# Fourier-layer tokenizer, linear-attention mixer and a thirty-step feed-forward iteration

A Trainium2 kernel in raw Bass, and a series of changes to it. Each change is traced through the code, then its result is given.

`build_tokenizer` runs four Fourier layers: the tensor engine does the transforms, mode products and pointwise sums in PSUM, the scalar and vector engines copy them out and apply batch norm and Gelu, and the tokens go to `hcat` in DRAM. `build_mixer` loads those tokens into `HT` in six groups and runs a normalization, linear attention with an exponential feature map, and a two-layer projection with a residual. Thirty iterations of a gated feed-forward step follow, each split into four parts that rotate over the eight PSUM banks. Every engine has its own instruction stream inside a block, and hand-placed semaphores order them: in the mixer, loads count in steps of 16 on `s_ht` and `s_in`, memsets count on `s_z`, and most hand-offs between engines have a counter of their own.

## The inputs

The reference program's inputs, by name, type and shape:

~~~text
x: float32 [32, 64, 64, 3]
txt: float32 [32, 128, 64]
L0_tok_fc0_w: float32 [3, 64]
L0_tok_fc0_b: float32 [64]
L0_tok_w1r: float32 [4, 64, 64, 16, 16]
L0_tok_w1i: float32 [4, 64, 64, 16, 16]
L0_tok_w2r: float32 [4, 64, 64, 16, 16]
L0_tok_w2i: float32 [4, 64, 64, 16, 16]
L0_tok_pw_w: float32 [4, 64, 64]
L0_tok_pw_b: float32 [4, 64]
L0_tok_gamma: float32 [4, 64]
L0_tok_beta: float32 [4, 64]
L0_tok_fc1_w: float32 [64, 128]
L0_tok_fc1_b: float32 [128]
L0_tok_fc2_w: float32 [128, 1]
L0_tok_fc2_b: float32 [1]
L0_attn_Wq: float32 [64, 64]
L0_attn_Wk: float32 [64, 64]
L0_attn_Wv: float32 [64, 64]
L0_attn_Wm: float32 [64, 64]
L0_attn_W1: float32 [128, 128]
L0_attn_W2: float32 [128, 64]
L0_attn_g1: float32 [64]
L0_attn_b1: float32 [64]
L0_attn_g2: float32 [64]
L0_attn_b2: float32 [64]
L0_ffn_ln_w: float32 [64]
L0_ffn_ln_b: float32 [64]
L0_ffn_W: float32 [64, 64]
L0_ffn_b: float32 [64]
~~~

## The kernel

This version passes the check below. Parts that the changes do not touch are left out, as marked.

~~~python
import numpy as np
B, H, W, C, LAYERS = 32, 64, 64, 64, 4
MODES = 16
KX, KY = 2 * MODES, MODES
NQ = 8
NK = 8
XP = 768
CH = 1024
HID = 128
TXT = 128
EPS = 1e-5
RSQRT_SEED = 0x5F3759DF
def first(L):
    return isinstance(L, int) and L == 0
def build_tokenizer(nc, t, hcat):
    import concourse.bass as bass
    from concourse import mybir
    from contextlib import ExitStack
    F32, I32, BF16 = mybir.dt.float32, mybir.dt.int32, mybir.dt.bfloat16
    ALU, ACT = mybir.AluOpType, mybir.ActivationFunctionType
    ds = bass.ds
    xparts = nc.dram_tensor("x_parts", [4, 16, 3, 8, XP], BF16, kind="Internal").ap()
    ydram = nc.dram_tensor("y_scratch", [NQ * NK, 128, CH], F32, kind="Internal").ap()
    with ExitStack() as ctx:
        def sb(name, shape, dt=F32):
            return ctx.enter_context(nc.sbuf_tensor(name, shape, dt))
        def sem(name):
            return ctx.enter_context(nc.semaphore(name))
        XY = sb("modes", [128, KX * KY * B])
        WM = sb("mode_weights", [128, 2, 4096])
        ARENA = sb("arena", [128, 16384])
        YC = sb("y_in", [128, 4, CH])
# ... lines 33 to 37 left out
        ID = sb("c_identity", [128, 128])
        AV = sb("c_average", [128, 128])
        PW = sb("pointwise_w", [128, 128])
# ... lines 41 to 45 left out
        PRM = sb("layer_params", [128, 3])
# ... lines 47 to 50 left out
        BN = sb("bn_stats", [128, 128, 6])
        MV = sb("bn_small", [128, 16])
        SS = sb("bn_scale_shift", [128, 2])
        XT = [ARENA[:, i * 8192:(i + 1) * 8192] for i in range(2)]
        XC = [ARENA[:, i * 4096:(i + 1) * 4096].rearrange("p (m f b) -> p m f b", f=2, b=B) for i in range(2)]
        YQ = [ARENA[:, i * 2048:(i + 1) * 2048] for i in range(2)]
        T3 = ARENA[:, 4096:6144]
        S4 = [ARENA[:, 8192 + i * 4096:8192 + (i + 1) * 4096] for i in range(2)]
        YO = [X1[:, i * CH:(i + 1) * CH] for i in range(4)]
        G = [ARENA[:, i * CH:(i + 1) * CH] for i in range(4)]
        TO = ARENA[0:32, 8192:8704]
        XS = [XY[:, i * 4 * XP:(i + 1) * 4 * XP] for i in range(2)]
        XPT = XY[:, 8 * XP:14 * XP].bitcast(BF16).rearrange("p (j a c) -> p j a c", j=4, a=3)
        XIN = [WM[:, 1, i * CH:(i + 1) * CH].bitcast(BF16) for i in range(2)]
        PS = [ctx.enter_context(nc.psum_tensor(f"ps{i}", [128, 1024], F32)) for i in range(4)]
# ... lines 66 to 84 left out
        HC_CREDIT = 1
        s_xt = sem("chunk_transposed")
        XT_CREDIT = 4
# ... lines 88 to 100 left out
        MX_CREDIT = 4
        s_mxe = sem("mode_products_read")
        MXE_CREDIT = 4
# ... lines 104 to 113 left out
        Y_CREDIT = 16
        s_ye = sem("y_read")
        YE_CREDIT = 2
        s_bn = sem("bn_stats_done")
        BN_CREDIT = 4
        s_st = [sem(f"chunk_stored{i}") for i in range(4)]
        ST_CREDIT = 16
# ... lines 121 to 129 left out
        TO_CREDIT = 2
        s_ts = sem("tokens_stored")
        TS_CREDIT = 128
        s_txt = sem("text_copied")
        block = ctx.enter_context(nc.Block())
        NCONST = 31
        SMALL = 22
        def loaded(L, phase, q, k):
            return 16 * (L * 32 + (phase - 1) * 16 + q * 2 + k // 4 + 1)
        def s2_bank(L, g):
            return psB[0 if first(L) else g]
        @block.sync
        def _(eng):
# ... lines 143 to 164 left out
            def images(quads):
                with quads as q:
                    for m in range(4):
                        eng.wait_ge(s_f0, q * NK + 2 * m + 2)
                        for a in range(3):
                            eng.dma_start(XIN[m % 2][32 * a:32 * a + 18, :].rearrange("r (n c) -> r n c", n=2),
                                          xchunks[ds(q * NK + 2 * m, 2)].rearrange("n r c -> r n c"))\
                               .then_inc(s_xin[m % 2], 16)
            def load(q, k):
                eng.dma_start(YC[:, k % 4, :], ydram[q * NK + k]).then_inc(s_yl[k % 4], 16)
            def passes(free, base, per, store=None, between=None):
# ... lines 176 to 178 left out
                def quad(q, last):
                    for k in range(NK):
                        if not (last and k >= 4):
                            eng.wait_ge(free, base + per * (q * NK + k + 1))
                            load(q + (k + 4) // NK, (k + 4) % NK)
                        if store is not None:
                            store(q, k)
                with eng.Fori(0, NQ - 1 if between is None else NQ - 3) as q:
                    quad(q, False)
                if between is not None:
                    for n in range(2):
                        between(n)
                        quad(NQ - 3 + n, False)
                quad(NQ - 1, True)
            def next_pass(L):
                for k in range(4):
                    eng.wait_ge(s_y, Y_CREDIT + L * 64 - 3 + k)
                    eng.wait_ge(s_st[k], ST_CREDIT + L * 256 - 240)
                    load(0, k)
            def mode_weights(L, c):
                for u in range(2):
                    eng.wait_ge(s_mx, L * 16 + 2 * c + u + 1)
                    eng.dma_start(WM[:, c % 2, u * 2048:(u + 1) * 2048],
                                  t["modew"][L * 8 + c, :, u * 2048:(u + 1) * 2048]).then_inc(s_wl[c % 2][u], 16)
# ... lines 203 to 232 left out
                def store(q, k):
                    eng.wait_ge(s_ye, YE_CREDIT + L * 64 + q * NK + k + 1)
                    eng.dma_start(ydram[q * NK + k], YO[k % 4]).then_inc(s_st[k % 4], 16)
# ... lines 236 to 239 left out
            next_pass(LAYERS)
            hv = hcat.rearrange("(q z bp) s w -> q z bp s w", z=2, bp=2)
            def store_tokens(q, k):
                if k < NK - 1:
# ... lines 244 to 252 left out
            def last_stored(n):
                for k in range(4):
                    eng.wait_ge(s_st[k], ST_CREDIT + LAYERS * 256)
# ... lines 256 to 258 left out
        def _(eng):
            eng.memset(PW[:, :], 0.0).then_inc(s_zero, 1)
            eng.memset(FC0[:, :], 0.0).then_inc(s_zero, 1)
            eng.memset(FC1[:, :, :], 0.0).then_inc(s_zero, 1)
            eng.memset(FC2P[:, :], 0.0).then_inc(s_zero, 1)
            eng.memset(WM[:, 1, 0:2 * CH], 0.0).then_inc(s_zero, 1)
            eng.dma_start(hcat[:, H:H + TXT, :], t["txt"]).then_inc(s_txt, 16)
            eng.wait_ge(s_txt, 16)
        @block.tensor
        def _(pe):
# ... lines 269 to 273 left out
            def fc0(q, k):
                pe.wait_ge(s_xin[k // 2 % 2], 48 * (q * 2 + k // 4 + 1))
                pe.wait_ge(s_hc, HC_CREDIT + q * NK + k)
                for half in range(2):
                    at = (k % 2) * CH + half * 512
                    last = pe.matmul(ps0[:, half * 512:half * 512 + 512], FC0S[:, :],
                                     XIN[k // 2 % 2][:, at:at + 512], start=True, stop=True)
                last.then_inc(s_f0, 1)
# ... lines 282 to 284 left out
            s4s = [x.rearrange("p (m r) -> p m r", r=32) for x in S4]
            def forward(L, q, i, images=False):
                pe.wait_ge(s_xt, XT_CREDIT + L * 64 + (q + 1) * NK)
                for g in range(4):
# ... lines 289 to 320 left out
            def turn(L, q, i, g):
                Q = L * NQ + q
# ... lines 323 to 329 left out
            def rows(L, q, g):
                Q = L * NQ + q
                if g == 0:
                    pe.wait_ge(s_t3e, T3E_CREDIT + (Q + 1) * 4)
                pe.wait_ge(s_s3e, Q * 8 + g + 1)
                pe.matmul(psS[g % 2], C3[:, g // 4, :], t3s[:, (g % 4) * 16:(g % 4) * 16 + 16, :, :],
                          start=True, stop=True).then_inc(s_s3, 1)
            def sums(L, q, i, k):
                Q = L * NQ + q
# ... lines 339 to 342 left out
                for half in range(2):
                    at = half * 512
                    pe.matmul(psY[k % 2][:, at:at + 512], PW[:, :], YC[:, k % 4, at:at + 512], start=True, stop=False)
                    for j in range(2):
                        last = pe.matmul(psY[k % 2][:, at + j * 256:at + j * 256 + 256],
                                         s4s[i][:, :, k * 4 + half * 2 + j], C4[:, :], start=False, stop=(j == 1))
                last.then_inc(s_y, 1)
            def inverse(L, q, i, prepare, finish):
# ... lines 351 to 358 left out
            def layer(L):
# ... lines 360 to 374 left out
                pe.wait_ge(s_pwl, 32 * (L + 1))
                inverse(L, 0, 0, True, False)
                with pe.Fori(0, 3) as h:
                    inverse(L, h * 2 + 1, 1, True, True)
                    inverse(L, h * 2 + 2, 0, True, True)
                inverse(L, 7, 1, True, True)
                inverse(L, 8, 0, False, True)
                pe.wait_ge(s_sm, L * SMALL + 1)
                pe.matmul(psT[0][:, 0:1], AV[:, :], MV[:, 0:1], start=True, stop=True).then_inc(s_av, 1)
# ... lines 384 to 414 left out
        def _(act):
# ... lines 416 to 423 left out
            def activate(L, phase, q, k):
# ... lines 425 to 436 left out
                else:
                    act.activation(YC[:, k % 4, :], YC[:, k % 4, :], ACT.Gelu, bias=SS[:, 1:2],
                                   scale=SS[:, 0:1]).then_inc(s_hc, 1)
            def read_s1(L, q, ahead=False):
                for g in range(4):
                    if ahead:
# ... lines 443 to 450 left out
            def high(L, c, i, u):
                act.wait_ge(s_mx, L * 16 + c * 2 + u + 1)
                act.activation(XC[i][64:128, u * 32:u * 32 + 32, 1, :], xyb[0:64, ds(c * 64 + u * 32, 32), :],
                               ACT.Copy).then_inc(s_xhi, 1)
            def read_modes(L, c, i, u):
                act.wait_ge(s_mx, MX_CREDIT + L * 16 + c * 2 + u + 1)
                act.activation(XY[:, ds(c * 2048 + u * 1024, 1024)], PS[i * 2 + u][:, :], ACT.Copy).then_inc(s_mxe, 1)
            def read_turned(L, q, g):
                Q = L * NQ + q
                act.wait_ge(s_t3, T3_CREDIT + Q * 4 + g + 1)
                if g == 0:
                    act.wait_ge(s_s3, Q * 8 + 1)
                act.activation(T3[:, g * 512:g * 512 + 512], psT[g % 2], ACT.Copy).then_inc(s_t3e, 1)
            def read_sum(L, q, k):
                n = L * 64 + q * NK + k
                act.wait_ge(s_y, Y_CREDIT + n + 1)
                act.wait_ge(s_st[k % 4], 16 * (L * 16 + q * 2 + k // 4) + 16)
                act.wait_ge(s_bn, n + 1)
                act.activation(YO[k % 4], psY[k % 2][:, :], ACT.Identity, bias=PRM[:, 2:3]).then_inc(s_ye, 1)
            def inverse(L, q, prepare, finish, ends):
                for k in range(NK):
                    if finish and not (ends and k == NK - 1):
                        activate(L, 1, q - 1 + (k + 1) // NK, (k + 1) % NK)
                    if finish:
                        read_sum(L, q - 1, k)
                    if prepare and k < 4:
                        read_turned(L, q, k)
            def layer(L):
# ... lines 479 to 500 left out
                act.wait_ge(s_prm, 32 * (L + 1))
                inverse(L, 0, True, False, False)
                activate(L, 1, 0, 0)
                with act.Fori(1, NQ) as q:
                    inverse(L, q, True, True, False)
                inverse(L, NQ, False, True, True)
            layer(0)
            with act.Fori(1, LAYERS) as L:
                layer(L)
            def hidden(q, k):
                for bp in range(2):
                    n = q * 16 + k * 2 + bp
                    act.wait_ge(s_f1, n + 1)
                    act.wait_ge(s_f2, n + 1)
                    act.activation(G[(k % 2) * 2 + bp], psA[bp][:, :], ACT.Gelu, bias=FC1B[:, 0:1]).then_inc(s_f1e, 1)
# ... lines 516 to 526 left out
        def _(dve):
# ... lines 528 to 530 left out
                def do(instruction, n):
                    instruction.then_inc(done, 1)
                    if n < 4:
                        dve.wait_ge(done, base + n)
# ... lines 535 to 551 left out
            def transposes(L, q, i):
                for k in range(NK):
                    dve.wait_ge(s_hc, HC_CREDIT + L * 128 + q * NK + k + 1)
                    if k == 0:
                        dve.wait_ge(s_s1, (L * NQ + q) * 4 + 4)
                    dve.transpose(XT[i][:, k * CH:k * CH + CH], YC[:, k % 4, :]).then_inc(s_xt, 1)
            def read_s2(L, q):
                for g in range(2):
                    dve.wait_ge(s_s2, S2_CREDIT + (L * NQ + q) * 2 + g + 1)
                    for bp in range(2):
                        src = s2_bank(L, g)[bp * 64:bp * 64 + 64, :].rearrange("p (ky ri z kx) -> p ri ky z kx", ky=8, ri=2, z=2)
                        for ri in range(2):
                            dve.tensor_copy(xo[ri * 64:ri * 64 + 64, q, bp, g * 8:g * 8 + 8, :, :],
                                            src[:, ri, :, :, :]).then_inc(s_s2e, 1)
            def forms(L, c, i):
                for u in range(2):
                    m = ds(c * 64 + u * 32, 32)
                    dve.wait_ge(s_s2e, S2E_CREDIT + L * 64 + 64)
                    dve.wait_ge(s_mx, L * 16 + c * 2 + u + 1)
                    dve.tensor_copy(XC[i][:, u * 32:u * 32 + 32, 0, :], xyb[:, m, :]).then_inc(s_xa, 1)
                    dve.tensor_scalar(XC[i][0:64, u * 32:u * 32 + 32, 1, :], xyb[64:128, m, :], -1.0, None,
                                      ALU.mult).then_inc(s_xlo, 1)
            yv = XY[:, :].rearrange("p (kx kyp ri b) -> p kyp b kx ri", kx=KX, kyp=8, ri=2)
            yqv = [y.rearrange("p (kyp b kx ri) -> p kyp b kx ri", kyp=8, b=4, kx=KX) for y in YQ]
            def stage(L, q, i):
                dve.wait_ge(s_mxe, MXE_CREDIT + L * 16 + 16)
                dve.wait_ge(s_t3, (L * NQ + q) * 4 + 4)
                for ri in range(2):
                    dve.tensor_copy(yqv[i][:, :, :, :, ri], yv[:, :, ds(q * 4, 4), :, ri]).then_inc(s_yq, 1)
            def read_rows(L, q, i, g):
                Q = L * NQ + q
                dve.wait_ge(s_s3, S3_CREDIT + Q * 8 + g + 1)
                if g == 0:
                    dve.wait_ge(s_y, Q * 8 + 8)
                dve.transpose(S4[i][:, g * 512:g * 512 + 512], psS[g % 2]).then_inc(s_s3e, 1)
            def stats(L, q, k):
                n = L * 64 + q * NK + k
                dve.wait_ge(s_ye, YE_CREDIT + n + 1)
                dve.bn_stats(BN[:, ds(q * 16 + k * 2, 1), :].rearrange("p a s -> p (a s)"), YO[k % 4][:, 0:512])
                dve.bn_stats(BN[:, ds(q * 16 + k * 2 + 1, 1), :].rearrange("p a s -> p (a s)"),
                             YO[k % 4][:, 512:1024]).then_inc(s_bn, 1)
# ... lines 593 to 604 left out
                def step(instruction):
                    instruction.then_inc(s_sm, 1)
                    steps[0] += 1
                    dve.wait_ge(s_sm, base + steps[0])
                def col(i):
                    return MV[:, i:i + 1]
# ... lines 611 to 634 left out
            def layer(L):
# ... lines 636 to 649 left out
                stage(L, 0, 0)
                inverse(L, 0, 0, True, False)
                with dve.Fori(0, 3) as h:
                    inverse(L, h * 2 + 1, 1, True, True)
                    inverse(L, h * 2 + 2, 0, True, True)
                inverse(L, 7, 1, True, True, following=False)
                inverse(L, 8, 0, False, True)
                scale_shift(L)
            layer(0)
# ... lines 659 to 667 left out
def build_mixer(nc, t, hcat, out):
# ... lines 669 to 672 left out
    ALU, ACT, AX = mybir.AluOpType, mybir.ActivationFunctionType, mybir.AxisListType
    L = H + TXT
    NT = B * L // 128
    NP = NT // 2
    NG = 6
    ITERS = 30
    ATT_EPS = 1e-6
    with ExitStack() as ctx:
        def sb(name, shape, dt=F32):
            return ctx.enter_context(nc.sbuf_tensor(name, shape, dt))
        def sem(name):
            return ctx.enter_context(nc.semaphore(name))
        HT = sb("tokens", [128, NT, C])
        XN = sb("tokens_normed", [128, NT, C])
        XNT = sb("tokens_normed_t", [128, NP, 128])
        QT = sb("queries_t", [128, NP, 128])
        KE = sb("keys", [128, NT, C])
        VE = sb("values", [128, NT, C + 1])
        VH = sb("values_halved", [128, 2, NT // 3, C + 1])
        KVM = sb("key_value", [128, B, 2, 128])
        MS = sb("message", [128, NT, C])
        MT = sb("message_t", [128, NP, 128])
        D = sb("centered", [128, NT, C])
        E = sb("work", [128, NT, C])
        HIDT = sb("hidden_t", [128, 2, NP, 128])
        ST = sb("row_stats", [128, 8, NT])
        WQ = sb("w_q", [128, 128])
        WKV = sb("w_kv", [128, 256])
        WMB = sb("w_m", [128, 128])
        W1X = sb("w_1_x", [128, 2, 128])
        W1M = sb("w_1_m", [128, 2, 128])
        W2 = sb("w_2", [128, C])
        GB = sb("gains", [128, 5, C])
        ID = sb("c_identity2", [128, 128])
        MASK = sb("c_heads", [128, 2, C])
        HALF = sb("c_halves", [128, 2])
        CEN = sb("c_center", [128, 128])
        WF = sb("w_ffn_t", [128, 128])
        LNW = sb("ffn_ln_w", [128, 1])
        LNB = sb("ffn_ln_b", [64, 1])
        LNBR = sb("ffn_ln_b_rows", [64, 128])
        WA = sb("w_ffn_scaled", [128, 128])
        RW = sb("w_ffn_centered", [128, 2, 65])
        MC = sb("c_mean_columns", [128, 2])
        BF = sb("ffn_bias", [128, C])
        PM = ctx.enter_context(nc.psum_tensor("pm", [128, 8 * 512], F32))
        PS = [PM[:, i * 512:i * 512 + 512] for i in range(8)]
        FY = [PM[:, i:i + 1024].rearrange("p (k r) -> p k r", k=2)[:, :, 0:390].rearrange("p k (j c) -> p k j c", c=65)
              for i in (2048, 3072)]
        s_ht = [sem(f"tokens_loaded{g}") for g in range(NG)]
        s_in = sem("mixer_inputs_loaded")
        s_z = sem("mixer_zeroed")
        s_dve = sem("dve_step")
        s_ln = [sem(f"ln{i}_centered") for i in range(4)]
        s_sq = [sem(f"ln{i}_squared") for i in range(4)]
        s_xn = sem("x_normed")
        s_xt = sem("x_turned")
        s_xte = sem("x_turned_read")
        s_kv = sem("kv_done")
        s_kvm = sem("k_clipped")
        s_kx = sem("k_exp_done")
        s_ke = sem("keys_ready")
        s_ve = sem("values_ready")
        s_q = sem("q_done")
        s_qm = sem("q_clipped")
        s_qx = sem("q_exp_done")
        s_qe = sem("queries_ready")
        s_c = sem("contexts_done")
        s_ce = sem("contexts_ready")
        s_m = sem("messages_done")
        s_me = sem("messages_ready")
        s_mt = sem("messages_turned")
        s_mte = sem("messages_turned_read")
        s_p = sem("messages_projected")
        s_pn = sem("messages_normed")
        s_pt = sem("normed_turned")
        s_pte = sem("normed_turned_read")
        s_h = sem("hidden_done2")
        s_he = sem("hidden_read2")
        s_o = sem("w2_done")
        s_wf = sem("ffn_weights")
        s_wfe = sem("ffn_weights_ready")
        s_r = sem("ffn_input_ready")
        s_th = sem("ffn_tanh")
        s_hp = sem("ffn_nudged")
        s_s = sem("ffn_gated")
        s_s2 = sem("ffn_squared")
        s_ft = sem("ffn_turned")
        s_fy = sem("ffn_product")
        s_sc = sem("ffn_scaled")
        s_ms = sem("ffn_mean_squared")
        s_ftr = sem("ffn_turned_read")
        FTE_CREDIT = 4
        FY_CREDIT = 4
        SC_CREDIT = 2
        s_fs = sem("ffn_small_step")
        s_pn2 = sem("w2_normed")
        s_res = sem("residual_added")
        s_fin = sem("result_ready")
        s_out = sem("out_stored")
        NIN = 28
        SMALL2 = 12
        PARTS = 4
        PT = NT // PARTS
        block = ctx.enter_context(nc.Block())
        def grp(x, g):
            return x[:, g * 8:g * 8 + 8, :]
        def bank(g):
            return PS[g][:, :].rearrange("p (t c) -> p t c", c=C)
        def pairs(x, g):
            return x[:, g * 4:g * 4 + 4, :].rearrange("p i t -> p (i t)")
        @block.sync
        def _(eng):
            tokens = hcat.rearrange("b s c -> (b s) c").rearrange("(t p) c -> p t c", p=128)
            for g in range(NG):
                eng.dma_start(grp(HT, g), tokens[:, g * 8:g * 8 + 8, :]).then_inc(s_ht[g], 16)
            eng.wait_ge(s_z, 6)
            for g in range(2):
                a = slice(64 * g, 64 * g + 64)
                for dst, src in ((WQ[a, a], "Wq"), (WKV[a, a], "Wk"), (WKV[a, 128 + 64 * g:192 + 64 * g], "Wv"),
                                 (WMB[a, a], "Wm"), (WF[a, a], "ffn_wt"), (LNW[a, :], "ln_w")):
                    eng.dma_start(dst, t[src]).then_inc(s_in, 16)
                eng.dma_start(W1X[a, g, :], t["W1"][0:64, :]).then_inc(s_in, 16)
                eng.dma_start(W1M[a, g, :], t["W1"][64:128, :]).then_inc(s_in, 16)
            for i, n in enumerate(("g1", "b1", "g2", "b2", "ffn_b")):
                eng.dma_start(GB[:, i, :], t[n].broadcast_to((128, C))).then_inc(s_in, 16)
            for dst, src in ((W2[:, :], t["W2"]), (ID[:, :], t["ident"]), (MASK[:, :, :], t["heads"]), (HALF[:, :], t["halves"]), (CEN[:, :], t["center"]),
                             (MC[:, :], t["meancol"])):
                eng.dma_start(dst, src).then_inc(s_in, 16)
            eng.dma_start(LNB[:, :], t["ln_b"]).then_inc(s_in, 16)
            eng.wait_ge(s_fin, NG)
            eng.dma_start(out.rearrange("b s c -> (b s) c").rearrange("(t p) c -> p t c", p=128), HT[:, :, :]).then_inc(s_out, 16)
            eng.wait_ge(s_out, 16)
        @block.gpsimd
        def _(eng):
            eng.memset(WQ[:, :], 0.0).then_inc(s_z, 1)
            eng.memset(WKV[:, :], 0.0).then_inc(s_z, 1)
            eng.memset(WMB[:, :], 0.0).then_inc(s_z, 1)
            eng.memset(WF[:, :], 0.0).then_inc(s_z, 1)
            eng.memset(W1X[:, :, :], 0.0).then_inc(s_z, 1)
            eng.memset(W1M[:, :, :], 0.0).then_inc(s_z, 1)
            eng.memset(VE[:, :, C:C + 1], 1.0).then_inc(s_z, 1)
            eng.wait_ge(s_xn, 2 * NG)
            eng.wait_ge(s_wfe, 1)
            eng.nop().then_inc(s_r, PARTS)
            bias = BF[:, :].rearrange("p (o c) -> p o c", o=1).broadcast_to((128, PT, C))
            with eng.Fori(0, ITERS) as n:
                for k in range(PARTS):
                    eng.wait_ge(s_sc, SC_CREDIT + PARTS * n + k + 1)
                    x = XN[:, k * PT:(k + 1) * PT, :]
                    eng.tensor_tensor(x, x, bias, ALU.add).then_inc(s_r, 1)
        def span(b):
            m, j = b // 2, 3 * (b // 2)
            full, i = (j, 0) if b % 2 == 0 else (j + 2, 1)
            return [(KE[:, full, :], VE[:, full, :]), (KE[:, j + 1, :], VH[:, i, m, :])]
        @block.tensor
        def _(pe):
            pe.wait_ge(s_in, 16 * NIN)
            for g in range(NG):
                pe.wait_ge(s_xn, g + 1)
                if g >= 2:
                    pe.wait_ge(s_xte, g - 1)
                for i in range(4):
                    last = pe.transpose(PS[6 + g % 2][:, i * 128:i * 128 + 128],
                                        XN[:, g * 8 + 2 * i:g * 8 + 2 * i + 2, :].rearrange("p t c -> p (t c)"), ID[:, :])
                last.then_inc(s_xt, 1)
            for u in range(2 * NG):
                if u % 2 == 0:
# ... lines 841 to 844 left out
                for i in range(2):
                    last = pe.matmul(PS[u % 6][:, i * 256:i * 256 + 256], XNT[:, u * 2 + i, :], WKV[:, :], start=True, stop=True)
                last.then_inc(s_kv, 1)
            for g in range(NG):
                if g >= 2:
                    pe.wait_ge(s_qe, g - 1)
                pe.matmul(PS[6 + g % 2][:, :], WQ[:, :], pairs(XNT, g), start=True, stop=True).then_inc(s_q, 1)
            pe.wait_ge(s_ke, 12)
            pe.wait_ge(s_ve, 14)
# ... lines 854 to 875 left out
                            last = pe.matmul(o[n * 64:n * 64 + 64, :], QT[:, j // 2, n * 64:n * 64 + 64],
                                             KVM[:, 2 * (j // 3) + n, j % 2, :], start=True, stop=True)
                last.then_inc(s_m, 1)
            for g in range(NG):
                pe.wait_ge(s_me, 2 * g + 2)
                if g >= 2:
                    pe.wait_ge(s_mte, g - 1)
                for i in range(4):
                    last = pe.transpose(PS[6 + g % 2][:, i * 128:i * 128 + 128],
                                        MS[:, g * 8 + 2 * i:g * 8 + 2 * i + 2, :].rearrange("p t c -> p (t c)"), ID[:, :])
                last.then_inc(s_mt, 1)
            pe.wait_ge(s_me, 12)
            for g in range(NG):
                pe.wait_ge(s_mte, g + 1)
                for i in range(4):
                    last = pe.matmul(PS[g][:, i * 128:i * 128 + 128], MT[:, g * 4 + i, :], WMB[:, :], start=True, stop=True)
                last.then_inc(s_p, 1)
            for g in range(NG):
                pe.wait_ge(s_pn, g + 1)
                if g >= 2:
                    pe.wait_ge(s_pte, g - 1)
                for i in range(4):
                    last = pe.transpose(PS[6 + g % 2][:, i * 128:i * 128 + 128],
                                        MS[:, g * 8 + 2 * i:g * 8 + 2 * i + 2, :].rearrange("p t c -> p (t c)"), ID[:, :])
                last.then_inc(s_pt, 1)
            pe.wait_ge(s_pte, NG)
            for u in range(2 * NG):
                g = u // 2
                if u >= 2:
                    pe.wait_ge(s_he, u - 1)
                pe.matmul(PS[6 + u % 2][:, :], W1X[:, u % 2, :], pairs(XNT, g), start=True, stop=False)
                pe.matmul(PS[6 + u % 2][:, :], W1M[:, u % 2, :], pairs(MT, g), start=False, stop=True).then_inc(s_h, 1)
            for g in range(NG):
                pe.wait_ge(s_he, 2 * g + 2)
                for j in range(8):
                    last = pe.matmul(PS[g][:, j * 64:j * 64 + 64], HIDT[:, j % 2, g * 4 + j // 2, :], W2[:, :], start=True, stop=True)
                last.then_inc(s_o, 1)
            pe.wait_ge(s_wf, 2)
            pe.matmul(PS[6][:, 0:128], CEN[:, :], WA[:, :], start=True, stop=True)
            pe.matmul(PS[7][:, 0:64], LNBR[:, :], WF[0:64, 0:64], start=True, stop=True).then_inc(s_wf, 1)
            pe.wait_ge(s_wfe, 1)
            pe.nop().then_inc(s_fy, FY_CREDIT)
            with pe.Fori(0, ITERS) as n:
                for k in range(PARTS):
                    m = PARTS * n + k
                    pe.wait_ge(s_s, m + 1)
                    pe.wait_ge(s_ftr, 2 * m + FTE_CREDIT)
                    for i in range(6):
                        j = k * PT + 2 * i
                        last = pe.transpose(PS[2 * (k % 2) + i // 3][:, (i % 3) * 128:(i % 3) * 128 + 128],
                                            MS[:, j:j + 2, :].rearrange("p t c -> p (t c)"), ID[:, :])
                        if i % 3 == 2:
                            last.then_inc(s_ft, 1)
                    pe.wait_ge(s_sc, m + SC_CREDIT - 1)
                    for i in range(6):
                        if i % 3 == 0:
                            pe.wait_ge(s_ftr, FTE_CREDIT + 2 * m + i // 3 + 1)
                        last = pe.matmul(PS[4 + 2 * (k % 2) + i // 3][:, (i % 3) * 130:(i % 3) * 130 + 130],
                                         MT[:, k * 6 + i, :], RW[:, :, :].rearrange("p g c -> p (g c)"), start=True, stop=True)
                    last.then_inc(s_fy, 1)
        @block.scalar
        def _(act):
            def squares(n):
                for g in range(NG):
                    act.wait_ge(s_ln[n], g + 1)
                    act.activation(grp(E, g), grp(D, g), ACT.Square).then_inc(s_sq[n], 1)
            squares(0)
            act.wait_ge(s_in, 16 * NIN)
            for g in range(NG):
                act.wait_ge(s_xt, g + 1)
                act.activation(pairs(XNT, g), PS[6 + g % 2][:, :], ACT.Copy).then_inc(s_xte, 1)
            for u in range(2 * NG):
                act.wait_ge(s_kv, u + 1)
                kv = PS[u % 6][:, :].rearrange("p (i k g c) -> p k i g c", i=2, k=2, g=2)
                act.wait_ge(s_z, 7)
                act.activation(VE[:, u * 4:u * 4 + 4, 0:C].rearrange("p (i g) c -> p i g c", g=2), kv[:, 1], ACT.Copy,
                               scale=1.0 / L).then_inc(s_ve, 1)
                act.wait_ge(s_kvm, u + 1)
                act.activation(E[:, u * 4:u * 4 + 4, :], E[:, u * 4:u * 4 + 4, :], ACT.Exp).then_inc(s_kx, 1)
            act.wait_ge(s_ve, 12)
            for i in range(2):
                act.activation(VH[:, i, :, :], VE[:, :, :].rearrange("p (m a) c -> p m a c", a=3)[:, :, 1, :], ACT.Copy,
                               scale=HALF[:, i:i + 1]).then_inc(s_ve, 1)
            for g in range(NG):
                act.wait_ge(s_qm, g + 1)
                act.activation(grp(D, g), grp(D, g), ACT.Exp).then_inc(s_qx, 1)
            for g in range(NG):
                act.wait_ge(s_mt, g + 1)
                act.activation(pairs(MT, g), PS[6 + g % 2][:, :], ACT.Copy).then_inc(s_mte, 1)
            squares(1)
            for g in range(NG):
                act.wait_ge(s_pt, g + 1)
                act.wait_ge(s_p, NG)
                act.activation(pairs(MT, g), PS[6 + g % 2][:, :], ACT.Copy).then_inc(s_pte, 1)
            for u in range(2 * NG):
                act.wait_ge(s_h, u + 1)
                act.activation(HIDT[:, u % 2, (u // 2) * 4:(u // 2) * 4 + 4, :].rearrange("p i t -> p (i t)"),
                               PS[6 + u % 2][:, :], ACT.Relu).then_inc(s_he, 1)
            squares(2)
            squares(3)
            def part(x, k):
                return x[:, k * PT:(k + 1) * PT, :]
            act.nop().then_inc(s_ftr, FTE_CREDIT)
            act.preload_act_table_set("silu_and_others")
            def tanh(m, k):
                act.wait_ge(s_r, m + 1)
                act.activation(part(D, k), part(XN, k), ACT.Tanh).then_inc(s_th, 1)
            def mean_square(m, k):
                act.wait_ge(s_fy, FY_CREDIT + m + 1)
                act.activation(ST[:, 4, k * PT:(k + 1) * PT].rearrange("p (b j) -> p b j", b=2), FY[k % 2][:, :, :, 64],
                               ACT.Square).then_inc(s_ms, 1)
            def quarter(m, k, before, after):
# ... lines 988 to 995 left out
                for i in range(2):
                    act.wait_ge(s_ft, 2 * m + i + 1)
                    act.activation(MT[:, k * 6 + i * 3:k * 6 + i * 3 + 3, :].rearrange("p i t -> p (i t)"),
                                   PS[2 * (k % 2) + i][:, 0:384], ACT.Copy).then_inc(s_ftr, 1)
                act.activation(part(E, k), part(MS, k), ACT.Square).then_inc(s_s2, 1)
# ... lines 1001 to 1003 left out
            with act.Fori(1, ITERS - 1) as n:
                for k in range(PARTS):
                    quarter(PARTS * n + k, k, True, True)
            for k in range(PARTS):
                quarter(PARTS * (ITERS - 1) + k, k, True, k < PARTS - 1)
            mean_square(PARTS * ITERS - 1, PARTS - 1)
        @block.vector
        def _(dve):
            steps = [0]
            def step(instruction):
                instruction.then_inc(s_dve, 1)
                steps[0] += 1
                dve.wait_ge(s_dve, steps[0])
            def spread(x, g):
                return x[:, g * 8:g * 8 + 8].rearrange("p (t o) -> p t o", o=1).broadcast_to((128, 8, C))
            def rsqrt(v, y, w, x, do):
                do(dve.tensor_scalar(y.bitcast(I32), v.bitcast(I32), -0.5, float(RSQRT_SEED), ALU.mult, ALU.add))
                do(dve.tensor_tensor(w, y, y, ALU.mult))
                do(dve.tensor_tensor(w, w, v, ALU.mult))
                do(dve.tensor_scalar(x, w, 0.375, -1.25, ALU.mult, ALU.add))
                do(dve.tensor_tensor(w, w, x, ALU.mult))
                do(dve.scalar_tensor_tensor(out=y, in0=w, scalar=1.875, in1=y, op0=ALU.add, op1=ALU.mult))
                do(dve.scalar_tensor_tensor(out=w, in0=y, scalar=-0.5, in1=y, op0=ALU.mult, op1=ALU.mult))
                do(dve.tensor_tensor(w, w, v, ALU.mult))
                do(dve.scalar_tensor_tensor(out=y, in0=w, scalar=1.5, in1=y, op0=ALU.add, op1=ALU.mult))
            def norm(n, src, ready, dst, done, gain=None):
                for g in range(NG):
                    if n == 0:
                        dve.wait_ge(s_ht[g], 16)
                    if ready is not None:
                        dve.wait_ge(ready, g + 1)
                    step(dve.tensor_reduce(ST[:, 0, g * 8:g * 8 + 8], src(g), axis=AX.X, op=ALU.add))
                step(dve.tensor_scalar(ST[:, 0, :], ST[:, 0, :], 1.0 / C, None, ALU.mult))
                for g in range(NG):
                    dve.tensor_tensor(grp(D, g), src(g), spread(ST[:, 0, :], g), ALU.subtract).then_inc(s_ln[n], 1)
                for g in range(NG):
                    dve.wait_ge(s_sq[n], g + 1)
                    step(dve.tensor_reduce(ST[:, 1, g * 8:g * 8 + 8], grp(E, g), axis=AX.X, op=ALU.add))
                step(dve.tensor_scalar(ST[:, 2, :], ST[:, 1, :], 1.0 / C, EPS, ALU.mult, ALU.add))
                rsqrt(ST[:, 2, :], ST[:, 3, :], ST[:, 4, :], ST[:, 5, :], step)
                for g in range(NG):
                    r = dve.tensor_tensor(grp(dst, g), grp(D, g), spread(ST[:, 3, :], g), ALU.mult)
                    if gain is not None:
                        step(r)
                        step(dve.tensor_tensor(grp(dst, g), grp(dst, g), GB[:, gain:gain + 1, :].broadcast_to((128, 8, C)), ALU.mult))
                        r = dve.tensor_tensor(grp(dst, g), grp(dst, g), GB[:, gain + 1:gain + 2, :].broadcast_to((128, 8, C)), ALU.add)
                    r.then_inc(done, 1)
            norm(0, lambda g: grp(HT, g), None, XN, s_xn)
            dve.wait_ge(s_in, 16 * NIN)
            dve.wait_ge(s_xn, NG)
            def key_clip(u):
                kv = PS[u % 6][:, :].rearrange("p (i k g c) -> p k i g c", i=2, k=2, g=2)
                dve.wait_ge(s_kv, u + 1)
                dve.wait_ge(s_ve, u + 1)
                dve.tensor_scalar(E[:, u * 4:u * 4 + 4, :].rearrange("p (i g) c -> p i g c", g=2), kv[:, 0], 0.0, None,
                                  ALU.min).then_inc(s_kvm, 1)
            def key_sum(u):
                kv = PS[u % 6][:, :].rearrange("p (i k gc) -> p k i gc", i=2, k=2)
                dve.wait_ge(s_kx, u + 1)
                dve.scalar_tensor_tensor(out=KE[:, u * 4:u * 4 + 4, :].rearrange("p (i g) c -> p i (g c)", g=2), in0=kv[:, 0],
                                         scalar=0.0, in1=E[:, u * 4:u * 4 + 4, :].rearrange("p (i g) c -> p i (g c)", g=2),
                                         op0=ALU.max, op1=ALU.add).then_inc(s_ke, 1)
            key_clip(0)
            for u in range(2 * NG):
                if u + 1 < 2 * NG:
                    key_clip(u + 1)
                key_sum(u)
            for g in range(NG):
                dve.wait_ge(s_q, g + 1)
                q = PS[6 + g % 2][:, :]
                d = grp(D, g).rearrange("p t c -> p (t c)")
                dve.tensor_scalar(d, q, 0.0, None, ALU.min).then_inc(s_qm, 1)
                dve.wait_ge(s_qx, g + 1)
                dve.scalar_tensor_tensor(out=pairs(QT, g), in0=q, scalar=0.0, in1=d, op0=ALU.max, op1=ALU.add).then_inc(s_qe, 1)
            for u in range(B // 4):
                dve.wait_ge(s_c, u + 1)
# ... lines 1080 to 1098 left out
            for g in range(NG):
                step(dve.tensor_tensor(grp(HT, g), grp(HT, g), grp(XN, g), ALU.add))
                step(dve.tensor_tensor(grp(HT, g), grp(HT, g), grp(MS, g), ALU.add))
            dve.tensor_scalar(WA[:, :], WF[:, :], LNW[:, 0:1], None, ALU.mult).then_inc(s_wf, 1)
            dve.tensor_copy(LNBR[:, :], LNB[:, 0:1].broadcast_to((64, 128))).then_inc(s_wf, 1)
# ... lines 1104 to 1107 left out
            dve.nop().then_inc(s_wfe, 1)
            norm(3, lambda g: grp(HT, g), None, XN, s_xn)
            def part(x, k):
                return x[:, k * PT:(k + 1) * PT, :]
            def nudge(m, k):
                dve.wait_ge(s_th, m + 1)
                dve.scalar_tensor_tensor(out=part(D, k), in0=part(D, k), scalar=0.01, in1=part(XN, k), op0=ALU.mult,
                                         op1=ALU.add).then_inc(s_hp, 1)
            def rescale(m, k):
                count = [0]
                def do(instruction):
                    instruction.then_inc(s_fs, 1)
                    count[0] += 1
                    dve.wait_ge(s_fs, m * SMALL2 + count[0])
                def st(i):
                    return ST[:, i, k * PT:(k + 1) * PT]
# ... lines 1124 to 1133 left out
            def quarter(m, k, before):
                nudge(m, k)
                if before:
                    rescale(m - 2, (k - 2) % PARTS)
# ... lines 1138 to 1146 left out
            for g in range(NG):
                dve.tensor_tensor(grp(HT, g), grp(HT, g), grp(XN, g), ALU.add).then_inc(s_fin, 1)
def constants():
    f = 2 * np.pi / 64
# ... lines 1151 to 1193 left out
def laid_out(i):
    g = {k: np.asarray(v) for k, v in i.items()}
    x = g["x"].reshape(8, 2, 2, 2, 8, 4, 64, 3).transpose(0, 4, 2, 7, 5, 1, 3, 6).reshape(4, 128, 768)
    def pack(a):
        return np.asarray(a).reshape(4, 64, 64, 4, 4, 16).transpose(0, 3, 1, 4, 5, 2)
# ... lines 1199 to 1202 left out
    return {"x": c(x), "txt": g["txt"], "modew": c(modew),
# ... lines 1204 to 1207 left out
            "fc2_w": g["L0_tok_fc2_w"], "fc2_b": g["L0_tok_fc2_b"].reshape(1, 1),
            **{k: g["L0_attn_" + k] for k in ("Wq", "Wk", "Wv", "Wm", "W1", "W2")},
            **{k: g["L0_attn_" + k].reshape(1, 64) for k in ("g1", "b1", "g2", "b2")},
            "ln_w": g["L0_ffn_ln_w"].reshape(64, 1), "ln_b": g["L0_ffn_ln_b"].reshape(64, 1),
            "ffn_wt": c(g["L0_ffn_W"].T), "ffn_b": g["L0_ffn_b"].reshape(1, 64)}
def kernel(**inputs):
# ... lines 1214 to 1216 left out
    from concourse.bass_utils import run_bass_kernel_spmd as run
    nc = bacc.Bacc("TRN2", target_bir_lowering=False, num_devices=1)
    F32 = mybir.dt.float32
    arrays, t = {}, {}
    for name, a in {**constants(), **laid_out(inputs)}.items():
        arrays[f"in_{name}"] = np.ascontiguousarray(a)
        t[name] = nc.dram_tensor(f"in_{name}", arrays[f"in_{name}"].shape, F32, kind="ExternalInput").ap()
    out = nc.dram_tensor("out_tokens", [B, H + TXT, C], F32, kind="ExternalOutput").ap()
    hcat = nc.dram_tensor("token_scratch", [B, H + TXT, C], F32, kind="Internal").ap()
    build_tokenizer(nc, t, hcat)
    build_mixer(nc, t, hcat, out)
    r = run(nc, [arrays], core_ids=[0])
    return r.results[0]["out_tokens"]
~~~

## The check

Each version is built for the chip and then run in the instruction-level simulator with its race detector on. The run must end, and the outputs must be finite and agree with the reference within bounds. A version can fail by a data race (a PSUM bank conflict among them), a semaphore race, a deadlock, NaN or inf, wrong values, a read of memory that it has not written, or a refusal by the build. The simulator fills memory that was never written with NaN and refuses most reads of bytes that still belong to an earlier tile.

## Change 1, to the kernel above

~~~diff
--- before.py
+++ after.py
@@ -940,7 +940,6 @@
                     act.wait_ge(s_ln[n], g + 1)
                     act.activation(grp(E, g), grp(D, g), ACT.Square).then_inc(s_sq[n], 1)
             squares(0)
-            act.wait_ge(s_in, 16 * NIN)
             for g in range(NG):
                 act.wait_ge(s_xt, g + 1)
                 act.activation(pairs(XNT, g), PS[6 + g % 2][:, :], ACT.Copy).then_inc(s_xte, 1)
~~~

The scalar engine no longer waits on `s_in` between `squares(0)` and its copies into `XNT`. Two things are to be checked: whether the activations that write `VH` read `HALF` only after its load has landed, and whether every `s_xt` increment that the scalar engine awaits comes after the tensor engine's own wait for `16 * NIN`.

`HALF` is read by the scalar engine as `scale=HALF[:, i:i + 1]` in the two activations into `VH`. Ahead of them in the same stream stand the six `act.wait_ge(s_xt, g + 1)` waits. The load of `HALF` is one of 16 + 5 + 6 + 1 = 28 loads on `s_in`, so a count of 16 * 28 = 448 cannot be reached without it. Once `s_xt` is known to follow that count, the `HALF` reads follow it too.

The tensor block opens with `pe.wait_ge(s_in, 16 * NIN)`. In `build_mixer` the only line that adds to `s_xt` is `last.then_inc(s_xt, 1)`, attached to transposes in the loop after that wait; the `s_xt` of `build_tokenizer` is another semaphore. All six increments therefore come after 448, and the first one already carries the scalar engine past every load.

Before that point the scalar engine runs only `squares(0)`, which reads `D` and writes `E` under `s_ln[0]`. Neither buffer is loaded by a DMA. The copies into `XNT` read PSUM, after the transposes that wrote it.

Verdict: it passes the check.

Result: the version passed the check.

## Change 2, to the kernel above

~~~diff
--- before.py
+++ after.py
@@ -1028,8 +1028,6 @@
                 do(dve.scalar_tensor_tensor(out=y, in0=w, scalar=1.5, in1=y, op0=ALU.add, op1=ALU.mult))
             def norm(n, src, ready, dst, done, gain=None):
                 for g in range(NG):
-                    if n == 0:
-                        dve.wait_ge(s_ht[g], 16)
                     if ready is not None:
                         dve.wait_ge(ready, g + 1)
                     step(dve.tensor_reduce(ST[:, 0, g * 8:g * 8 + 8], src(g), axis=AX.X, op=ALU.add))
@@ -1048,8 +1046,8 @@
                         step(dve.tensor_tensor(grp(dst, g), grp(dst, g), GB[:, gain:gain + 1, :].broadcast_to((128, 8, C)), ALU.mult))
                         r = dve.tensor_tensor(grp(dst, g), grp(dst, g), GB[:, gain + 1:gain + 2, :].broadcast_to((128, 8, C)), ALU.add)
                     r.then_inc(done, 1)
+            dve.wait_ge(s_in, 16 * NIN)
             norm(0, lambda g: grp(HT, g), None, XN, s_xn)
-            dve.wait_ge(s_in, 16 * NIN)
             dve.wait_ge(s_xn, NG)
             def key_clip(u):
                 kv = PS[u % 6][:, :].rearrange("p (i k g c) -> p k i g c", i=2, k=2, g=2)
~~~

The vector engine drops its per-group waits on `s_ht` in `norm` and waits on `s_in` before the first `norm` instead of after it. Two things are to be checked: whether `s_in` reaching `16 * NIN` implies that all six `HT` group loads have landed, and whether `s_in` can reach that count without any progress by the vector engine.

The six `HT` loads add to `s_ht[g]`, not to `s_in`; the 448 counts come from 28 later loads. All are issued by the sync engine. Each `HT` group spans 128 partitions, and so does the later load into `W2[:, :]`. By the Trainium skill's DMA page, an outermost dimension of 128 spreads a copy over all 16 engines, each consuming its ring in order, and each engine's semaphore increment is a strongly ordered write that lands only after every earlier write from that engine.

The value 16 * 28 is the complete total, so it contains all 16 increments of the `W2` load, one per engine. Each of those landed after that engine's share of all six `HT` groups. When the vector engine passes the wait, `HT` is fully written, and the reductions in `norm` read landed tokens.

The sync engine's only wait before these loads is `eng.wait_ge(s_z, 6)`. The gpsimd block runs seven memsets before its first wait, so `s_z` reaches 6 and `s_in` reaches 448 without the vector engine.

Verdict: it passes the check.

Result: the version passed the check.

## Change 3, to the kernel above

~~~diff
--- before.py
+++ after.py
@@ -947,7 +947,7 @@
             for u in range(2 * NG):
                 act.wait_ge(s_kv, u + 1)
                 kv = PS[u % 6][:, :].rearrange("p (i k g c) -> p k i g c", i=2, k=2, g=2)
-                act.wait_ge(s_z, 7)
+                act.wait_ge(s_z, 5)
                 act.activation(VE[:, u * 4:u * 4 + 4, 0:C].rearrange("p (i g) c -> p i g c", g=2), kv[:, 1], ACT.Copy,
                                scale=1.0 / L).then_inc(s_ve, 1)
                 act.wait_ge(s_kvm, u + 1)
~~~

The scalar engine's wait on `s_z` before it writes `VE` is lowered from seven to five. Two things are to be checked: whether the memset of column `C` of `VE` is complete before the activations into `VH` read that column, and whether it is complete before the tensor engine reads `VE` through `span`.

Seven memsets add to `s_z`, in the order `WQ`, `WKV`, `WMB`, `WF`, `W1X`, `W1M`, and seventh `VE[:, :, C:C + 1]`. A count of five is reached with `W1X`. The scalar engine also waited for `s_in`, whose loads follow `eng.wait_ge(s_z, 6)` on the sync queue, and that brings it to six memsets. Its `s_kv` and `s_kvm` waits lead back to engines that waited for the same `s_in`. The next gpsimd signal after the memsets is the one on `s_r`, far later.

The activations into `VE` write columns `0:C` only. Then `act.wait_ge(s_ve, 12)` counts those twelve writes, and the first activation into `VH` reads `VE[:, :, :]` rearranged, the middle tile of every three with all `C + 1` columns. Column `C` belongs to the seventh memset, which nothing places before this read: a data race on `VE`.

The tensor engine has the same gap, since `span` hands it `VE[:, full, :]`. It waits for `s_ve` to reach 14, which includes both `VH` activations, so the scalar read comes first.

Verdict: it fails with a data race.

Result: the version failed with a data race.

~~~text
RaceCondition: Single-core race (core 0)
READ(values) without proper synchronization with prior op WRITE(values) which is Pool instruction #17, but this READ is only synchronized with Pool instructions through #16.
Prior Instruction I-7766 :  PL Memset out=[dt.float32@values_set+64:[[3120, 128], [65, 48]]] mode=Const constant=1065353216  update:S[mixer_zeroed]++1
Current Instruction I-8486 : ACT Activation wait:S[values_ready]>=12 out=[dt.float32@values_halved_set:[[2080, 128], [1, 1040]]] in=[dt.float32@values_set+65:[[3120, 128], [195, 16], [1, 65]], 0, dt.float32@c_halves_set:[[2, 128], [1, 1]], 0] func=ActivationFunctionType.Copy  update:S[values_ready]++1
~~~
